# A change to a kernel

A Trainium2 kernel in raw Bass. Each change is traced through the code before it is run; then its result is given, and at the end why.

## The inputs

From the reference program:

~~~python
kernel_name = 'mk_gnn_preln_d1_gnn_r8_5bf8d1'
_drawn_inputs = setup_inputs
def setup_inputs(seed: int=0):
    np.random.seed(seed)
    _w = jnp.asarray
    def _rec_inputs():
        import jax
        import jax.numpy as jnp
        _gk = jax.random.key(seed)
        x = -0.000202 + 1 * jax.random.normal(jax.random.fold_in(_gk, 1), (12500, 128), jnp.float32)
        src = jax.random.randint(jax.random.fold_in(_gk, 2), (400000,), 0, 12500, jnp.int32)
        dst = jnp.minimum((12500 * jax.random.uniform(jax.random.fold_in(_gk, 3), (400000,)) ** 2.0).astype(jnp.int32), 99999)
        _o = jnp.argsort(dst, stable=True)
        src = src[_o]
        dst = dst[_o]
        edge_attr_64 = 0.000155561 + 1.00019 * jax.random.normal(jax.random.fold_in(_gk, 11), (400000, 64), jnp.float32)
        return (x, src, dst, edge_attr_64)
    x, src, dst, edge_attr_64 = _rec_inputs()
    def _L0_gnn_setup():
        import jax, jax.numpy as jnp
        import numpy as np
        N_NODES, N_EDGES = (6250, 75000)
        NODE_DIM, EDGE_DIM = (128, 64)
        H, HD = (4, 32)
        key = jax.random.key(seed)
        k = jax.random.split(key, 6)
        node_features = jax.random.normal(k[0], (N_NODES, NODE_DIM), jnp.float32)
        edge_indices = jax.random.randint(k[1], (2, N_EDGES), 0, N_NODES, jnp.int32)
        edge_features = jax.random.normal(k[2], (N_EDGES, EDGE_DIM), jnp.float32)
        W_node = jax.random.normal(k[3], (H * HD, NODE_DIM), jnp.float32) / np.sqrt(NODE_DIM).astype(np.float32)
        W_edge = jax.random.normal(k[4], (H * HD, EDGE_DIM), jnp.float32) / np.sqrt(EDGE_DIM).astype(np.float32)
        a = jax.random.normal(k[5], (H, 3 * HD), jnp.float32)
        return {'node_features': node_features, 'edge_indices': edge_indices, 'edge_features': edge_features, 'W_node': W_node, 'W_edge': W_edge, 'a': a}
    _L0_gnn_all = _L0_gnn_setup()
    _L0_gnn_in = {k: v for k, v in _L0_gnn_all.items() if k in ('W_node', 'W_edge', 'a')}
    del _L0_gnn_all
    return {'x': x, 'src': src, 'dst': dst, 'edge_attr_64': edge_attr_64, 'L0_gnn_W_node': _L0_gnn_in['W_node'], 'L0_gnn_W_edge': _L0_gnn_in['W_edge'], 'L0_gnn_a': _L0_gnn_in['a']}
def setup_inputs(seed=0):
    import zlib
    import numpy as np
    out = dict(_drawn_inputs(seed))
    spreads = {}
    factors = {}
    for name, (base, spread) in spreads.items():
        noise = np.random.default_rng([zlib.crc32(name.encode()), seed]).standard_normal(out[name].shape)
        drawn = base * np.exp(spread * noise) if base else spread * noise
        out[name] = jnp.asarray(drawn.astype(out[name].dtype))
    for name, factor in factors.items():
        out[name] = (out[name] * factor).astype(out[name].dtype)
    return out
~~~

## The kernel

This version passes the check below. Parts that the changes do not touch are left out, as marked.

~~~python
from contextlib import ExitStack
import concourse.bass as bass
from concourse import mybir
F32 = mybir.dt.float32
I32 = mybir.dt.int32
ALU = mybir.AluOpType
ACT = mybir.ActivationFunctionType
AX_X = mybir.AxisListType.X
P = 128
CHUNK = 25
SLOTS = CHUNK + 1
GROUP = 7
OUT_GROUP = 14
EPS = 1e-5
SLOPE = 0.2
def gnn_kernel(nc, x, src, dst_runs, dst, run_heads, run_edges, feats, w_node, w_node_t, w_edge, a_cols, out):
    E, N, D = dst.shape[0] * dst.shape[1], out.shape[0], out.shape[1]
    H = 4
    HD = D // H
    FE = w_edge.shape[1]
    RUN = E // P
    T = RUN // CHUNK
    PAIRS = SLOTS // 2
    KT = N // P
    HW = HD + 1
    W = H * HW
    RW = W + H
    HEADS, HEAD = run_heads.shape[1], dst.shape[1]
    assert RUN == T * CHUNK and T % 2 == 1 and N == KT * P and KT % (2 * GROUP) == 0
    table = nc.dram_tensor("table", (N, W), F32).ap()
    tgt_table = nc.dram_tensor("tgt_table", (N, H), F32).ap()
    first_edge = nc.dram_tensor("first_edge", (N, 1), I32).ap()
    seeds = nc.dram_tensor("seeds", (E + N, H), F32).ap()
    running = nc.dram_tensor("running", (E + P, RW), F32).ap()
    table_v = table.rearrange("(p k) w -> p k w", p=P)
    tgt_table_v = tgt_table.rearrange("(p k) h -> p (k h)", p=P)
    first_edge_v = first_edge.rearrange("(p k) o -> p (k o)", p=P)
    seeds_v = seeds[0:E, :].rearrange("(p c) h -> p (c h)", p=P)
# ... lines 39 to 41 left out
    with ExitStack() as ctx:
        def sb(name, shape, dt=F32):
            return ctx.enter_context(nc.sbuf_tensor(name, shape, dt))
        def sem(name):
            return ctx.enter_context(nc.semaphore(name))
        wn = sb("wn", [P, D])
        we2 = sb("we2", [P, 2, FE])
        ac = sb("ac", [P, 3])
        ab = sb("ab", [P, 3, H])
        wc = sb("wc", [P, RW])
        wscore = sb("wscore", [P, 2, H])
        ident = sb("ident", [P, P])
        ones = sb("ones", [P, P])
        node_i = sb("node_i", [P, KT + 1], I32)
        node_id = sb("node_id", [P, KT + 1])
        heads_i = sb("heads_i", [P, HEADS], I32)
        heads_f = sb("heads_f", [P, HEADS])
        junk = sb("junk", [P, HEADS])
        junk2 = sb("junk2", [P, HEAD])
        piece = sb("piece", [P, KT])
        piece_i = sb("piece_i", [P, 2, GROUP], I32)
        below = sb("below", [P, KT])
        half_id = sb("half_id", [P, KT])
        fe = sb("fe", [P, KT + 1])
        fe_i = sb("fe_i", [P, KT], I32)
        deg = sb("deg", [P, KT])
        some = sb("some", [P, KT])
        none_n = sb("none_n", [P, KT])
        spare = sb("spare", [P, KT])
# ... lines 71 to 82 left out
        ht = sb("ht", [P, GROUP * D])
        tab = sb("tab", [P, 2, GROUP, RW])
# ... lines 85 to 117 left out
        probe_rows = [dump[:, :, :, :].rearrange("p b c w -> p (b c w)")[:, 0:GROUP * HEAD].rearrange("p (i e) -> p i e", e=HEAD),
                      sums[:, :, :, :, :].rearrange("p b h w s -> p (b h w s)")[:, 0:GROUP * HEAD].rearrange("p (i e) -> p i e", e=HEAD)]
        probe_rows = [r.bitcast(I32) for r in probe_rows]
        zeros = fade_w[:, :, :, :, :].rearrange("p b h w s -> p (b h w s)")[:, 0:RUN * H // 2]
        def as_groups(buffer, width):
            return buffer[:, 0:2 * OUT_GROUP * width].rearrange("p (b k w) -> p b k w", b=2, k=OUT_GROUP)
# ... lines 124 to 138 left out
        banks = ctx.enter_context(nc.psum_tensor("banks", [P, 8, 512], F32))
        def pair(name):
            return [sem(f"{name}{b}") for b in range(2)]
        heads_in, weights_in, edges_in = sem("heads_in"), sem("weights_in"), sem("edges_in")
        zeros_set, seeds_zeroed = sem("zeros_set"), sem("seeds_zeroed")
        node_iota, ident_zero, ident_set, ones_set, ids_ready = sem("node_iota"), sem("ident_zero"), sem("ident_set"), sem("ones_set"), sem("ids_ready")
        cleared, spread_a, vectors, weights_ready = sem("cleared"), sem("spread_a"), sem("vectors"), sem("weights_ready")
        shifted, held = sem("shifted"), sem("held")
        located, pool_past, dve_past = sem("located"), sem("pool_past"), sem("dve_past")
        counted, pieces, piece_ready, probe_in, probed = sem("counted"), sem("pieces"), sem("piece_ready"), pair("probe_in"), sem("probed")
        x_in, x_stats, x_aggr, x_var, x_dev, x_rstd, x_normed = pair("x_in"), sem("x_stats"), sem("x_aggr"), sem("x_var"), sem("x_dev"), sem("x_rstd"), sem("x_normed")
        transposed, ht_ready, projected, tab_ready, table_out, tgt_kept = pair("transposed"), sem("ht_ready"), sem("projected"), sem("tab_ready"), pair("table_out"), sem("tgt_kept")
        tgt_out, node_step, nodes_placed, first_out = sem("tgt_out"), sem("node_step"), sem("nodes_placed"), sem("first_out")
        edge_step, tail_diag, tail_spread, same_ready, tail_ready, tail_end_in, tail_step = (
            sem("edge_step"), sem("tail_diag"), sem("tail_spread"), sem("same_ready"), sem("tail_ready"), sem("tail_end_in"), sem("tail_step"))
        run_seed_in, staged, seed_out, seeds_ready = sem("run_seed_in"), sem("staged"), pair("seed_out"), sem("seeds_ready")
        src_in, dstc_in, seed_in, feat_in, rows_in = pair("src_in"), pair("dstc_in"), pair("seed_in"), pair("feat_in"), pair("rows_in")
        carries, scores_ready, kept, seeded, tgt_filled, added, scored, leaked, floored, topped = (
            sem("carries"), sem("scores_ready"), sem("kept"), sem("seeded"), sem("tgt_filled"), sem("added"), sem("scored"), sem("leaked"),
# ... lines 158 to 168 left out
        block = ctx.enter_context(nc.Block())
        def at_least(eng, s, value):
            if not (isinstance(value, int) and value <= 0):
                eng.wait_ge(s, value)
        def pairwise(eng, n, step, lagging=None, lag=1):
            def both(t, b, before):
                step(t, b, before)
                if lagging and not (isinstance(t, int) and t < lag):
                    if lag == 1:
                        lagging(t - 1, 1 - b, before if b else before - 1)
                    else:
                        lagging(t - 2, b, before - 1)
            peeled = 2 + n % 2
            for t in range(peeled):
                both(t, t % 2, t // 2)
            with eng.Fori(0, (n - peeled) // 2) as j:
                for i in range(2):
                    both(peeled + 2 * j + i, (peeled + i) % 2, (peeled + i) // 2 + j)
            if lagging:
                for t in range(n - lag, n):
                    lagging(t, t % 2, t // 2)
        NG = KT // GROUP
        NO = KT // OUT_GROUP
        assert NG % 2 == 0 and NO % 2 == 1
        @block.sync
        def _(sp):
            sp.dma_start(heads_i[:, :], run_heads).then_inc(heads_in, 16)
            sp.dma_start(wn[:, :], w_node).then_inc(weights_in, 16)
            sp.dma_start(wc[:, 0:W].rearrange("p (h w) -> p h w", h=H)[:, :, 0:HD],
                         w_node_t.rearrange("p (h w) -> p h w", h=H)).then_inc(weights_in, 16)
            for half in range(2):
                sp.dma_start(we2[:, half, :], w_edge).then_inc(weights_in, 16)
            sp.dma_start(ac[:, :], a_cols).then_inc(weights_in, 16)
            sp.dma_start(re_i[:, :], run_edges).then_inc(edges_in, 16)
            sp.wait_ge(zeros_set, 1)
            for half in range(2):
                sp.dma_start(seeds_v[:, half * (RUN * H // 2):(half + 1) * (RUN * H // 2)], zeros).then_inc(seeds_zeroed, 16)
            def load_x(g, b, before):
                at_least(sp, transposed[b], before)
                sp.dma_start(xg[:, b, :, :], x_v[:, bass.ds(g * (GROUP * D), GROUP * D)].rearrange("p (k d) -> p k d", k=GROUP)).then_inc(x_in[b], 16)
            def store_rows(g, b, before):
                sp.wait_ge(tab_ready, g + 1)
                sp.dma_start(table_v[:, bass.ds(g * GROUP, GROUP), :], tab[:, b, :, 0:W]).then_inc(table_out[b], 16)
            def load_inputs(t, b):
                sp.dma_start(src_c[:, b, :], src[:, bass.ds(t * CHUNK, CHUNK)]).then_inc(src_in[b], 16)
                sp.dma_start(dst_c[:, b, :], dst_runs[:, bass.ds(t * CHUNK, SLOTS)]).then_inc(dstc_in[b], 16)
                sp.dma_start(feat_c[:, b, :, :].rearrange("p i e -> p (i e)"), feats[bass.ds(t * P, P), :]).then_inc(feat_in[b], 16)
            pairwise(sp, NG, load_x, store_rows, lag=2)
            for b in range(2):
                load_inputs(b, b)
            sp.wait_ge(tgt_kept, NG)
            sp.dma_start(tgt_table_v, tgt_all[:, :, :].rearrange("p k h -> p (k h)")).then_inc(tgt_out, 16)
            sp.wait_ge(located, 1)
            sp.dma_start(fe[0:P - 1, KT:KT + 1], fe[1:P, 0:1]).then_inc(shifted, 16)
            sp.wait_ge(nodes_placed, 1)
            sp.dma_start(first_edge_v, fe_i[:, :]).then_inc(first_out, 16)
            sp.wait_ge(run_seed_in, 16)
            for b in range(2):
                sp.wait_ge(seed_out[b], 16 * GROUP * NG // 2)
            sp.dma_start(seeds_v[:, 0:H], run_seed[:, :]).then_inc(seeds_ready, 16)
            sp.wait_ge(seeds_ready, 16)
            def store_running(t, b, before):
                sp.wait_ge(dump_ready, t + 1)
                sp.dma_start(running_v[:, bass.ds(t * (CHUNK * RW), CHUNK * RW)],
                             dump[:, b, :, :].rearrange("p c w -> p (c w)")).then_inc(dumped[b], 16)
            def load_chunk(t, b, before):
                at_least(sp, terms_ready, t - 1)
                if not isinstance(t, int) or t >= 2:
                    load_inputs(t, b)
                sp.dma_start(seed_c[:, b, :, :], seeds_v[:, bass.ds(t * (CHUNK * H), CHUNK * H)].rearrange("p (c h) -> p c h", h=H)).then_inc(seed_in[b], 16)
            pairwise(sp, T, load_chunk, store_running, lag=2)
            def load_x_again(g, b, before):
                at_least(sp, y_ready, g - 1)
                sp.dma_start(x_g[:, b, :, :], x_v[:, bass.ds(g * (OUT_GROUP * D), OUT_GROUP * D)].rearrange("p (k d) -> p k d", k=OUT_GROUP)).then_inc(xg_in[b], 16)
            def store_y(g, b, before):
                sp.wait_ge(y_ready, g + 1)
                sp.dma_start(out_v[:, bass.ds(g * (OUT_GROUP * D), OUT_GROUP * D)], y_g[:, b, :, :].rearrange("p k d -> p (k d)")).then_inc(y_out[b], 16)
            sp.wait_ge(terms_ready, T)
            pairwise(sp, NO, load_x_again, store_y, lag=2)
            sp.wait_ge(y_out[0], 16 * ((NO + 1) // 2))
            sp.wait_ge(y_out[1], 16 * (NO // 2))
        @block.gpsimd
        def _(pool):
            def gather(to, rows_of, idx):
                return pool.indirect_dma_start(to, None, rows_of, bass.IndirectOffsetOnAxis(ap=idx, axis=0))
            def scatter(rows_of, idx, values):
                return pool.indirect_dma_start(rows_of, bass.IndirectOffsetOnAxis(ap=idx, axis=0), values, None)
            pool.iota(node_i[:, :], pattern=[[1, KT + 1]], base=0, channel_multiplier=KT).then_inc(node_iota, 1)
            pool.iota(run_spare_i[:, :], pattern=[[0, 1]], base=E, channel_multiplier=1).then_inc(node_iota, 1)
            pool.memset(ident[:, :], 0.0).then_inc(ident_zero, 1)
            pool.memset(ones[:, :], 1.0).then_inc(ones_set, 1)
            pool.wait_ge(ident_zero, 1)
            pool.affine_select(out=ident[:, :], in_=ident[:, :], compare_op=ALU.not_equal, fill=1.0, base=0,
                               pattern=[[-1, P]], channel_multiplier=1).then_inc(ident_set, 1)
            def probe(s, b, before):
                at_least(pool, probed, GROUP * (s - 1))
                pool.wait_ge(piece_ready, s + 1)
                pool.sem_inc(pool_past, 1)
                for i in range(GROUP):
                    gather(probe_rows[b][:, i, :], dst, piece_i[:, b, i:i + 1]).then_inc(probe_in[b], 16)
            pairwise(pool, NG, probe)
            def place_seeds():
                pool.wait_ge(edges_in, 16)
                pool.wait_ge(tgt_out, 16)
                gather(run_seed[:, :], tgt_table, re_i[:, 0:1]).then_inc(run_seed_in, 16)
                pool.wait_ge(seeds_zeroed, 32)
                def scatter_seeds(g, b, before):
                    pool.wait_ge(staged, 2 * g + 2)
                    pool.sem_inc(pool_past, 1)
                    for i in range(GROUP):
                        scatter(seeds, seed_idx[:, b, i:i + 1], seed_val[:, b, i, :]).then_inc(seed_out[b], 16)
                pairwise(pool, NG, scatter_seeds)
                pool.wait_ge(first_out, 16)
                pool.wait_ge(tail_ready, 1)
                gather(tail_end_i[:, :], first_edge, tail_next_i[:, :]).then_inc(tail_end_in, 16)
            for b in range(2):
                pool.wait_ge(table_out[b], 16 * NG // 2)
            def gather_chunk(t, b, before):
                pool.wait_ge(src_in[b], 16 * (before + 1))
                pool.sem_inc(pool_past, 1)
                for c in range(CHUNK):
                    gather(rows[:, b, c, :], table, src_c[:, b, c:c + 1]).then_inc(rows_in[b], 16)
            def gather_and_seed(t, b, before):
                gather_chunk(t, b, before)
                if isinstance(t, int) and t == 0:
                    place_seeds()
            pairwise(pool, T, gather_and_seed)
            pool.wait_ge(dumped[0], 16 * ((T + 1) // 2))
            pool.wait_ge(dumped[1], 16 * (T // 2))
            pool.wait_ge(tail_step, 3)
            gather(tail_row[:, :], running[0:E, :], tail_last_i[:, :]).then_inc(tail_row_in, 16)
            pool.wait_ge(merged_ready, 1)
            scatter(running, tail_put_i[:, :], merged[:, :]).then_inc(merged_out, 16)
            pool.wait_ge(merged_out, 16)
            def gather_last(g, b, before):
                pool.wait_ge(last_staged, g + 1)
                at_least(pool, y_ready, g - 1)
                pool.sem_inc(pool_past, 1)
                for i in range(OUT_GROUP):
                    gather(fin_rows[:, b, i, :], running[0:E, :], last_idx[:, b, i:i + 1]).then_inc(fin_in[b], 16)
            pairwise(pool, NO, gather_last)
        @block.tensor
        def _(pe):
            pe.wait_ge(weights_in, 16 * 5)
            pe.wait_ge(spread_a, H)
            pe.matmul(banks[:, 7, 0:2 * H], wn[:, :], ab[:, 0:2, :].rearrange("p j h -> p (j h)"), start=True, stop=True).then_inc(vectors, 1)
            pe.matmul(banks[:, 7, 2 * H:3 * H], we2[:, :, :].rearrange("p a f -> p (a f)"), ab[:, 2, :], start=True, stop=True).then_inc(vectors, 1)
            pe.wait_ge(tail_diag, 1)
            pe.wait_ge(ones_set, 1)
            pe.matmul(banks[:, 6, 0:P], ones[:, :], diag[:, 0, :], start=True, stop=True).then_inc(tail_spread, 1)
            pe.wait_ge(ident_set, 1)
            pe.wait_ge(weights_ready, 3)
            pe.wait_ge(same_ready, 1)
            def project(g, b, before):
                pe.wait_ge(x_normed, g + 1)
                at_least(pe, ht_ready, 2 * g)
                for i in range(GROUP):
                    last = pe.transpose(banks[:, 2 * b + i // 4, (i % 4) * P:(i % 4 + 1) * P], xg[:, b, i, :], ident[:, :])
                last.then_inc(transposed[b], 1)
                pe.wait_ge(ht_ready, 2 * g + 2)
                at_least(pe, tab_ready, g)
                for i in range(GROUP):
                    last = pe.matmul(banks[:, 4 + i // 2, (i % 2) * RW:(i % 2 + 1) * RW], ht[:, i * P:(i + 1) * P], wc[:, :],
                                     start=True, stop=True)
                last.then_inc(projected, 1)
            pairwise(pe, NG, project)
            pe.wait_ge(tab_ready, NG)
            def score_chunk(t, b, before):
                pe.wait_ge(feat_in[b], 16 * (before + 1))
                for i in range(PAIRS):
                    last = pe.matmul(banks[:, b, i * 2 * H:(i + 1) * 2 * H], feat_c[:, b, i, :],
                                     wscore[:, :, :].rearrange("p a h -> p (a h)"), start=True, stop=True)
                last.then_inc(scores_ready, 1)
            pairwise(pe, T, score_chunk)
            pe.wait_ge(gmax_diag, 1)
            pe.matmul(banks[:, 2, :], ones[:, :], diag[:, :, :].rearrange("p h q -> p (h q)"), start=True, stop=True).then_inc(gmax_spread, 1)
            pe.wait_ge(tail_scaled, 1)
            pe.matmul(banks[:, 3, 0:W], same[:, :], tail_s[:, :, :].rearrange("p h w -> p (h w)"), start=True, stop=True).then_inc(tail_sums, 1)
        @block.scalar
        def _(act):
            def count_piece(s, b, before):
                act.wait_ge(probe_in[b], 16 * GROUP * (before + 1))
                for i in range(GROUP):
                    at_least(act, probed, s * GROUP + i)
                    act.activation(junk2[:, :], probe_rows[b][:, i, :], ACT.Sign, bias=half_id[:, bass.ds(s * GROUP + i, 1)], scale=-1.0,
                                   accum_out=below[:, bass.ds(s * GROUP + i, 1)]).then_inc(probed, 1)
            def deviation(g, b, before):
                act.wait_ge(x_var, g + 1)
                act.activation(dev[:, :], var[:, :], ACT.Sqrt).then_inc(x_dev, 1)
            def relu(g, b, before):
                act.wait_ge(transposed[b], before + 1)
                at_least(act, projected, g)
                flat = banks[:, 2 * b:2 * b + 2, :].rearrange("p a n -> p (a n)")
                act.activation(ht[:, 0:4 * P], flat[:, 0:4 * P], ACT.Relu).then_inc(ht_ready, 1)
                act.activation(ht[:, 4 * P:GROUP * P], flat[:, 4 * P:GROUP * P], ACT.Relu).then_inc(ht_ready, 1)
            def relu_and_count(g, b, before):
                relu(g, b, before)
                count_piece(g, b, before)
            pairwise(act, NG, deviation, relu_and_count)
            act.wait_ge(nodes_placed, 3)
            act.wait_ge(tgt_kept, NG)
            def stage_seeds(g, b, before):
                at_least(act, seed_out[b], 16 * GROUP * before)
                act.activation(seed_idx[:, b, :], seed_at[:, bass.ds(g * GROUP, GROUP)], ACT.Copy).then_inc(staged, 1)
                act.activation(seed_val[:, b, :, :], tgt_all[:, bass.ds(g * GROUP, GROUP), :], ACT.Copy).then_inc(staged, 1)
            pairwise(act, NG, stage_seeds)
            def exps(t, b):
                act.wait_ge(expo_ready, t + 1)
                act.activation(expd[:, :, :, :], expo[:, :, :, :], ACT.Exp).then_inc(exps_ready, 1)
            def widen(t, b):
                act.wait_ge(fade_ready, t + 1)
                at_least(act, summed, t - 1)
                act.activation(fade_w[:, b, :, :, :], fade[:, b, :, None, :].to_broadcast([P, H, HW, SLOTS]), ACT.Copy).then_inc(fade_wide, 1)
            def carry(t, b):
                act.wait_ge(summed, t)
                act.activation(terms[:, :, :, 0], sums[:, 1 - b, :, :, CHUNK], ACT.Copy).then_inc(carried, 1)
            def empty(t, b, before):
                act.wait_ge(summed, t + 1)
                at_least(act, dumped[b], 16 * before)
                act.activation(dump[:, b, :, 0:W].rearrange("p c (h w) -> p h w c", h=H), sums[:, b, :, :, 1:SLOTS], ACT.Copy)
                act.activation(dump[:, b, :, W:RW].rearrange("p c h -> p h c"), top[:, b, :, 1:SLOTS], ACT.Copy).then_inc(dump_ready, 1)
            def weights(t, b, before):
                exps(t, b)
                widen(t, b)
                if not (isinstance(t, int) and t == 0):
                    carry(t, b)
            pairwise(act, T, weights, empty)
            act.wait_ge(tail_max, 1)
            act.activation(ge[:, :, :], gd[:, :, :], ACT.Exp).then_inc(tail_scale, 1)
            def stage_last(g, b, before):
                at_least(act, fin_in[b], 16 * OUT_GROUP * before)
                act.activation(last_idx[:, b, :], last_at[:, bass.ds(g * OUT_GROUP, OUT_GROUP)], ACT.Copy).then_inc(last_staged, 1)
            def fin_exps(g, b, before):
                act.wait_ge(fin_exp_in, g + 1)
                act.activation(d1[:, :, :], fin_top[:, :, :], ACT.Exp, scale=-1.0).then_inc(fin_exp, 1)
            pairwise(act, NO, stage_last, fin_exps)
        @block.vector
        def _(dve):
            dve.wait_ge(heads_in, 16)
            dve.tensor_copy(heads_f[:, :], heads_i[:, :]).then_inc(ids_ready, 1)
            dve.wait_ge(node_iota, 2)
            dve.tensor_copy(run_spare[:, :], run_spare_i[:, :])
            dve.tensor_copy(node_id[:, :], node_i[:, :]).then_inc(ids_ready, 1)
            dve.tensor_scalar(half_id[:, :], node_i[:, 0:KT], -0.5, None, ALU.add)
            dve.memset(ab[:, :, :], 0.0).then_inc(cleared, 1)
            dve.memset(wscore[:, :, :], 0.0).then_inc(cleared, 1)
            dve.memset(zeros, 0.0).then_inc(zeros_set, 1)
            dve.wait_ge(ids_ready, 2)
            def find_piece(s, b, before):
                for i in range(GROUP):
                    at_least(dve, counted, s * GROUP + i)
                    dve.tensor_scalar(junk[:, :], heads_f[:, :], node_id[:, bass.ds(s * GROUP + i, 1)], None, ALU.is_lt, ALU.add,
                                      accum_out=piece[:, bass.ds(s * GROUP + i, 1)]).then_inc(counted, 1)
                dve.wait_ge(counted, (s + 1) * GROUP)
                at = bass.ds(s * GROUP, GROUP)
                dve.tensor_scalar(piece[:, at], piece[:, at], -1.0, 0.0, ALU.add, ALU.max).then_inc(pieces, 1)
                dve.wait_ge(pieces, s + 1)
                at_least(dve, probe_in[b], 16 * GROUP * before)
                dve.tensor_copy(piece_i[:, b, :], piece[:, at]).then_inc(piece_ready, 1)
            dve.wait_ge(cleared, 2)
            dve.wait_ge(weights_in, 16 * 5)
            for h in range(H):
                dve.tensor_copy(ab[HD * h:HD * (h + 1), :, h], ac[HD * h:HD * (h + 1), :]).then_inc(spread_a, 1)
            dve.wait_ge(vectors, 2)
            dve.tensor_copy(wc[:, 0:W].rearrange("p (h w) -> p h w", h=H)[:, :, HD], banks[:, 7, 0:H])
            dve.tensor_copy(wc[:, W:RW], banks[:, 7, H:2 * H]).then_inc(weights_ready, 1)
            for half in range(2):
                dve.tensor_copy(wscore[FE * half:FE * (half + 1), half, :], banks[FE * half:FE * (half + 1), 7, 2 * H:3 * H]).then_inc(weights_ready, 1)
            step = 0
            def link(s, ins):
                nonlocal step
                step += 1
                ins.then_inc(s, 1)
                dve.wait_ge(s, step)
# ... lines 443 to 451 left out
            link(edge_step, dve.tensor_tensor(rep[:, :], bt[:, 3:4], cont[:, :], ALU.mult))
            dve.tensor_scalar(tail_next_i[:, :], re[:, 1:2], 1.0, None, ALU.add).then_inc(tail_ready, 1)
            dve.wait_ge(ident_set, 1)
            dve.tensor_scalar(diag[:, 0, :], ident[:, :], tail_id[:, 0:1], None, ALU.mult).then_inc(tail_diag, 1)
            dve.wait_ge(tail_spread, 1)
            dve.tensor_scalar(same[:, :], banks[:, 6, 0:P], tail_id[:, 0:1], None, ALU.is_equal).then_inc(same_ready, 1)
            def normalize(g, b, before):
                dve.wait_ge(x_in[b], 16 * (before + 1))
                for i in range(GROUP):
                    last = dve.bn_stats(st[:, i, :], xg[:, b, i, :])
                last.then_inc(x_stats, 1)
                dve.wait_ge(x_stats, g + 1)
                dve.sem_inc(dve_past, 1)
                for i in range(GROUP):
                    last = dve.bn_aggr(mv[:, i, :], st[:, i, :])
                last.then_inc(x_aggr, 1)
                dve.wait_ge(x_aggr, g + 1)
                dve.tensor_scalar(var[:, :], mv[:, :, 1], EPS, None, ALU.add).then_inc(x_var, 1)
                dve.wait_ge(x_dev, g + 1)
                dve.reciprocal(rstd[:, :], dev[:, :]).then_inc(x_rstd, 1)
                dve.wait_ge(x_rstd, g + 1)
                for i in range(GROUP):
                    last = dve.tensor_scalar(xg[:, b, i, :], xg[:, b, i, :], mv[:, i, 0:1], rstd[:, i:i + 1], ALU.subtract, ALU.mult)
                last.then_inc(x_normed, 1)
            def take_rows(g, b, before):
                dve.wait_ge(projected, g + 1)
                at_least(dve, table_out[b], 16 * before)
                dve.tensor_copy(tab[:, b, 0:GROUP - 1, :].rearrange("p (a i) w -> p a (i w)", i=2), banks[:, 4:7, 0:2 * RW])
                dve.tensor_copy(tab[:, b, GROUP - 1, :], banks[:, 7, 0:RW]).then_inc(tab_ready, 1)
                dve.wait_ge(tab_ready, g + 1)
                dve.tensor_scalar(tgt_all[:, bass.ds(g * GROUP, GROUP), :], tab[:, b, :, W:RW], 1.0, None, ALU.mult).then_inc(tgt_kept, 1)
            def find_and_normalize(t, b, before):
                find_piece(t, b, before)
                normalize(t, b, before)
            pairwise(dve, NG, find_and_normalize, take_rows)
            step = 0
            link(node_step, dve.memset(fe[:, KT:KT + 1], float(E)))
            dve.wait_ge(probed, KT)
            link(node_step, dve.tensor_scalar(below[:, :], below[:, :], 0.5, HEAD / 2, ALU.mult, ALU.add))
            dve.scalar_tensor_tensor(fe[:, 0:KT], piece[:, :], float(HEAD), below[:, :], ALU.mult, ALU.add).then_inc(located, 1)
            dve.wait_ge(shifted, 16)
            link(node_step, dve.tensor_tensor(deg[:, :], fe[:, 1:KT + 1], fe[:, 0:KT], ALU.subtract))
            link(node_step, dve.tensor_scalar(some[:, :], deg[:, :], 0.0, None, ALU.is_gt))
# ... lines 495 to 497 left out
            link(node_step, dve.tensor_tensor(seed_at[:, :], seed_at[:, :], some[:, :], ALU.mult))
            dve.tensor_copy(fe_i[:, :], fe[:, 0:KT]).then_inc(nodes_placed, 1)
            dve.tensor_tensor(seed_at[:, :], seed_at[:, :], spare[:, :], ALU.add).then_inc(nodes_placed, 1)
            dve.tensor_scalar(last_at[:, :], fe[:, 1:KT + 1], -1.0, 0.0, ALU.add, ALU.max).then_inc(nodes_placed, 1)
            dve.memset(keep[:, :, 0], 0.0)
            for b in range(2):
# ... lines 504 to 508 left out
            def scan(dst_ap, factors, plus, combine):
                return dve.tensor_tensor_scan(dst_ap, factors, plus, 0.0, ALU.mult, combine)
            def flat(ap):
                return ap.rearrange("p h s -> p (h s)")
            def flat4(ap):
                return ap.rearrange("p h w s -> p (h w s)")
            def chunk(t, b, before):
                at_least(dve, summed, t)
                dve.wait_ge(dstc_in[b], 16 * (before + 1))
                dve.tensor_tensor(keep[:, :, 1:SLOTS], dst_c[:, b, None, 1:SLOTS].to_broadcast([P, H, CHUNK]),
                                  dst_c[:, b, None, 0:CHUNK].to_broadcast([P, H, CHUNK]), ALU.is_equal).then_inc(kept, 1)
                dve.wait_ge(seed_in[b], 16 * (before + 1))
                dve.tensor_copy(seed_s[:, :, 0], tgt_s[:, :, CHUNK])
                dve.tensor_copy(seed_s[:, :, 1:SLOTS], seed_c[:, b, :, :].rearrange("p c h -> p h c")).then_inc(seeded, 1)
                dve.wait_ge(seeded, t + 1)
                dve.wait_ge(kept, t + 1)
                scan(flat(tgt_s[:, :, :]), flat(keep[:, :, :]), flat(seed_s[:, :, :]), ALU.add).then_inc(tgt_filled, 1)
                dve.wait_ge(tgt_filled, t + 1)
                dve.wait_ge(scores_ready, t + 1)
                dve.tensor_tensor(att[:, :, :], banks[:, b, 0:CHUNK * H].rearrange("p (c h) -> p h c", h=H), tgt_s[:, :, 1:SLOTS], ALU.add).then_inc(added, 1)
                dve.wait_ge(added, t + 1)
                dve.wait_ge(rows_in[b], 16 * CHUNK * (before + 1))
                rows_h = rows[:, b, :, :].rearrange("p c (h w) -> p h w c", h=H)
                dve.tensor_tensor(att[:, :, :], att[:, :, :], rows_h[:, :, HD, :], ALU.add).then_inc(scored, 1)
                dve.wait_ge(scored, t + 1)
                dve.scalar_tensor_tensor(att[:, :, :], att[:, :, :], SLOPE, att[:, :, :], ALU.mult, ALU.max).then_inc(leaked, 1)
                dve.wait_ge(leaked, t + 1)
                dve.tensor_copy(att_s[:, :, 0], top[:, 1 - b, :, CHUNK])
                dve.tensor_scalar(att_s[:, :, 1:SLOTS], att[:, :, :], 0.0, None, ALU.max).then_inc(floored, 1)
                dve.wait_ge(floored, t + 1)
                at_least(dve, dump_ready, t - 1)
                scan(flat(top[:, b, :, :]), flat(keep[:, :, :]), flat(att_s[:, :, :]), ALU.max).then_inc(topped, 1)
                dve.wait_ge(topped, t + 1)
                dve.tensor_tensor(expo[:, 0, :, :], keep[:, :, 1:SLOTS], top[:, b, :, 0:CHUNK], ALU.mult).then_inc(faded, 1)
# ... lines 543 to 546 left out
                dve.wait_ge(exps_ready, t + 1)
                dve.scalar_tensor_tensor(expd[:, 0, :, :], expo[:, 0, :, :], 0.0, expd[:, 0, :, :], ALU.is_ge, ALU.max).then_inc(held, 1)
                dve.wait_ge(held, t + 1)
                dve.scalar_tensor_tensor(fade[:, b, :, 1:SLOTS], expd[:, 0, :, :], 1.0, keep[:, :, 1:SLOTS], ALU.min, ALU.mult).then_inc(fade_ready, 1)
                at_least(dve, summed, t)
                dve.wait_ge(fade_ready, t + 1)
                dve.tensor_tensor(terms[:, :, :, 1:SLOTS], rows_h, expd[:, 1, :, None, :].to_broadcast([P, H, HW, CHUNK]), ALU.mult).then_inc(terms_ready, 1)
                dve.wait_ge(terms_ready, t + 1)
                dve.wait_ge(fade_wide, t + 1)
                at_least(dve, carried, t)
                at_least(dve, dump_ready, t - 1)
                scan(flat4(sums[:, b, :, :, :]), flat4(fade_w[:, b, :, :, :]), flat4(terms[:, :, :, :]), ALU.add).then_inc(summed, 1)
            pairwise(dve, T, chunk)
            dve.wait_ge(tail_end_in, 16)
# ... lines 561 to 565 left out
            dve.wait_ge(topped, T)
            dve.tensor_tensor(diag[:, :, :], ident[:, None, :].to_broadcast([P, H, P]), top[:, 0, :, CHUNK:SLOTS].to_broadcast([P, H, P]), ALU.mult).then_inc(gmax_diag, 1)
            dve.wait_ge(gmax_spread, 1)
            link(tail_step, dve.tensor_tensor(mask4[:, :, :], banks[:, 2, :].rearrange("p (h q) -> p h q", h=H), same[:, None, :].to_broadcast([P, H, P]), ALU.mult))
# ... lines 570 to 572 left out
            dve.tensor_tensor(gd[:, 0, :], top[:, 0, :, CHUNK], merged[:, W:RW], ALU.subtract)
            dve.tensor_tensor(gd[:, 1, :], tail_row[:, W:RW], merged[:, W:RW], ALU.subtract).then_inc(tail_max, 1)
            dve.wait_ge(tail_scale, 1)
            dve.wait_ge(summed, T)
            dve.tensor_tensor(tail_s[:, :, :], sums[:, 0, :, :, CHUNK], ge[:, 0, :, None].to_broadcast([P, H, HW]), ALU.mult).then_inc(tail_scaled, 1)
            row_h = tail_row[:, 0:W].rearrange("p (h w) -> p h w", h=H)
            link(tail_step, dve.tensor_tensor(row_h, row_h, ge[:, 1, :, None].to_broadcast([P, H, HW]), ALU.mult))
            dve.wait_ge(tail_sums, 1)
            dve.tensor_tensor(merged[:, 0:W], banks[:, 3, 0:W], tail_row[:, 0:W], ALU.add).then_inc(merged_ready, 1)
            def finish(g, b, before):
                dve.wait_ge(fin_in[b], 16 * OUT_GROUP * (before + 1))
                fin_h = fin_rows[:, b, :, 0:W].rearrange("p k (h w) -> p k h w", h=H)
                at = bass.ds(g * OUT_GROUP, OUT_GROUP)
                dve.tensor_copy(fin_top[:, :, :], fin_rows[:, b, :, W:RW]).then_inc(fin_exp_in, 1)
                dve.wait_ge(fin_exp, g + 1)
                dve.tensor_tensor(d2[:, :, :], d1[:, :, :], none_n[:, at, None].to_broadcast([P, OUT_GROUP, H]), ALU.mult).then_inc(fin_step, 1)
                dve.wait_ge(fin_step, 4 * g + 1)
                dve.tensor_tensor(d2[:, :, :], d2[:, :, :], fin_h[:, :, :, HD], ALU.add).then_inc(fin_step, 1)
                dve.wait_ge(fin_step, 4 * g + 2)
                dve.reciprocal(d2[:, :, :], d2[:, :, :]).then_inc(fin_step, 1)
                dve.wait_ge(fin_step, 4 * g + 3)
                dve.tensor_tensor(d2[:, :, :], d2[:, :, :], some[:, at, None].to_broadcast([P, OUT_GROUP, H]), ALU.mult).then_inc(fin_step, 1)
                dve.wait_ge(fin_step, 4 * g + 4)
                at_least(dve, y_out[b], 16 * before)
                y_h = y_g[:, b, :, :].rearrange("p k (h w) -> p k h w", h=H)
                dve.tensor_tensor(y_h, fin_h[:, :, :, 0:HD], d2[:, :, :, None].to_broadcast([P, OUT_GROUP, H, HD]), ALU.mult).then_inc(fin_free, 1)
                dve.wait_ge(fin_free, g + 1)
                dve.wait_ge(xg_in[b], 16 * (before + 1))
                dve.tensor_tensor(y_g[:, b, :, :], y_g[:, b, :, :], x_g[:, b, :, :], ALU.add).then_inc(y_ready, 1)
            pairwise(dve, NO, finish)
def kernel(**inputs):
# ... lines 604 to 606 left out
    x, src, dst = (np.asarray(inputs[n]) for n in ("x", "src", "dst"))
    feats = np.asarray(inputs["edge_attr_64"])
    w_node, w_edge, a = (np.asarray(inputs[f"L0_gnn_{n}"]) for n in ("W_node", "W_edge", "a"))
# ... lines 610 to 613 left out
    heads = edges // 625
# ... lines 615 to 617 left out
    dst_runs = np.full((P, run + 1), -1, dst.dtype)
    dst_runs[:, 1:] = dst.reshape(P, run)
    run_edges = np.full((P + 2, 5), -1, dst.dtype)
# ... lines 621 to 623 left out
    cols = np.zeros((P, chunks, SLOTS, fe), feats.dtype)
    cols[:, :, :CHUNK] = feats.reshape(P, chunks, CHUNK, fe)
    feats_t = cols.reshape(P, chunks, SLOTS // 2, 2, fe).transpose(1, 3, 4, 2, 0).reshape(chunks * 2 * fe, -1)
    n_heads, hd = a.shape[0], a.shape[1] // 3
    arrays = {
        "x": x_rows,
        "src": src.reshape(P, run),
        "dst_runs": dst_runs,
        "dst": dst.reshape(heads, -1),
        "run_heads": np.broadcast_to(dst.reshape(heads, -1)[:, 0], (P, heads)),
        "run_edges": run_edges[:P],
        "feats": feats_t,
        "w_node": w_node,
        "w_node_t": w_node.T,
        "w_edge": w_edge,
        "a_cols": a.reshape(n_heads, 3, hd).transpose(0, 2, 1).reshape(n_heads * hd, 3),
    }
    arrays = {n: np.ascontiguousarray(v) for n, v in arrays.items()}
    nc = bacc.Bacc("TRN2", target_bir_lowering=False, num_devices=1)
    args = {n: nc.dram_tensor(f"in_{n}", v.shape, mybir.dt.from_np(v.dtype), kind="ExternalInput").ap() for n, v in arrays.items()}
    out = nc.dram_tensor("out", (padded, d), F32, kind="ExternalOutput").ap()
# ... lines 645 to 648 left out
~~~

## The check

Each version is built for the chip and then run in the instruction-level simulator with its race detector on. The run must end, and the outputs must be finite and agree with the reference within bounds. A version can fail by a data race, a semaphore race, a deadlock, NaN or inf, wrong values, a read of memory that it has not written, or a refusal by the build. The simulator fills memory that was never written with NaN and refuses most reads of bytes that still belong to an earlier tile.

## Change 1, to the kernel above

~~~diff
--- before.py
+++ after.py
@@ -2,6 +2,7 @@
 import concourse.bass as bass
 from concourse import mybir
 F32 = mybir.dt.float32
+BF16 = mybir.dt.bfloat16
 I32 = mybir.dt.int32
 ALU = mybir.AluOpType
 ACT = mybir.ActivationFunctionType
@@ -13,7 +14,7 @@
 OUT_GROUP = 14
 EPS = 1e-5
 SLOPE = 0.2
-def gnn_kernel(nc, x, src, dst_runs, dst, run_heads, run_edges, feats, w_node, w_node_t, w_edge, a_cols, out):
+def gnn_kernel(nc, x, src, dst_runs, dst, heads, run_edges, feats, w_node, w_node_t, w_edge, a_cols, out):
     E, N, D = dst.shape[0] * dst.shape[1], out.shape[0], out.shape[1]
     H = 4
     HD = D // H
@@ -25,8 +26,9 @@
     HW = HD + 1
     W = H * HW
     RW = W + H
-    HEADS, HEAD = run_heads.shape[1], dst.shape[1]
-    assert RUN == T * CHUNK and T % 2 == 1 and N == KT * P and KT % (2 * GROUP) == 0
+    HEADS, HEAD = dst.shape
+    QT = HEADS // P
+    assert HEADS == QT * P and RUN == T * CHUNK and T % 2 == 1 and N == KT * P and KT % (2 * GROUP) == 0
     table = nc.dram_tensor("table", (N, W), F32).ap()
     tgt_table = nc.dram_tensor("tgt_table", (N, H), F32).ap()
     first_edge = nc.dram_tensor("first_edge", (N, 1), I32).ap()
@@ -54,10 +56,13 @@
         ones = sb("ones", [P, P])
         node_i = sb("node_i", [P, KT + 1], I32)
         node_id = sb("node_id", [P, KT + 1])
-        heads_i = sb("heads_i", [P, HEADS], I32)
-        heads_f = sb("heads_f", [P, HEADS])
-        junk = sb("junk", [P, HEADS])
-        junk2 = sb("junk2", [P, HEAD])
+        group_i = sb("group_i", [P, GROUP, P], I32)
+        group_id = sb("group_id", [P, GROUP, P])
+        heads_i = sb("heads_i", [P, QT], I32)
+        head = sb("head", [P, 2, QT])
+        past = sb("past", [P, QT, GROUP, P], BF16)
+        ones_b = sb("ones_b", [P, 1], BF16)
+        signs = sb("signs", [P, 2, HEAD])
         piece = sb("piece", [P, KT])
         piece_i = sb("piece_i", [P, 2, GROUP], I32)
         below = sb("below", [P, KT])
@@ -145,7 +150,7 @@
         cleared, spread_a, vectors, weights_ready = sem("cleared"), sem("spread_a"), sem("vectors"), sem("weights_ready")
         shifted, held = sem("shifted"), sem("held")
         located, pool_past, dve_past = sem("located"), sem("pool_past"), sem("dve_past")
-        counted, pieces, piece_ready, probe_in, probed = sem("counted"), sem("pieces"), sem("piece_ready"), pair("probe_in"), sem("probed")
+        heads_moved, compared, pieces_summed, pieces, piece_ready, probe_in, probed = sem("heads_moved"), sem("compared"), sem("pieces_summed"), sem("pieces"), sem("piece_ready"), pair("probe_in"), sem("probed")
         x_in, x_stats, x_aggr, x_var, x_dev, x_rstd, x_normed = pair("x_in"), sem("x_stats"), sem("x_aggr"), sem("x_var"), sem("x_dev"), sem("x_rstd"), sem("x_normed")
         transposed, ht_ready, projected, tab_ready, table_out, tgt_kept = pair("transposed"), sem("ht_ready"), sem("projected"), sem("tab_ready"), pair("table_out"), sem("tgt_kept")
         tgt_out, node_step, nodes_placed, first_out = sem("tgt_out"), sem("node_step"), sem("nodes_placed"), sem("first_out")
@@ -192,7 +197,7 @@
         assert NG % 2 == 0 and NO % 2 == 1
         @block.sync
         def _(sp):
-            sp.dma_start(heads_i[:, :], run_heads).then_inc(heads_in, 16)
+            sp.dma_start(heads_i[:, :], heads).then_inc(heads_in, 16)
             sp.dma_start(wn[:, :], w_node).then_inc(weights_in, 16)
             sp.dma_start(wc[:, 0:W].rearrange("p (h w) -> p h w", h=H)[:, :, 0:HD],
                          w_node_t.rearrange("p (h w) -> p h w", h=H)).then_inc(weights_in, 16)
@@ -254,6 +259,7 @@
             def scatter(rows_of, idx, values):
                 return pool.indirect_dma_start(rows_of, bass.IndirectOffsetOnAxis(ap=idx, axis=0), values, None)
             pool.iota(node_i[:, :], pattern=[[1, KT + 1]], base=0, channel_multiplier=KT).then_inc(node_iota, 1)
+            pool.iota(group_i[:, :, :], pattern=[[1, GROUP], [KT, P]], base=0, channel_multiplier=0).then_inc(node_iota, 1)
             pool.iota(run_spare_i[:, :], pattern=[[0, 1]], base=E, channel_multiplier=1).then_inc(node_iota, 1)
             pool.memset(ident[:, :], 0.0).then_inc(ident_zero, 1)
             pool.memset(ones[:, :], 1.0).then_inc(ones_set, 1)
@@ -320,6 +326,12 @@
             pe.wait_ge(weights_ready, 3)
             pe.wait_ge(same_ready, 1)
             def project(g, b, before):
+                pe.wait_ge(compared, g + 1)
+                at_least(pe, pieces, g)
+                for i in range(GROUP):
+                    for q in range(QT):
+                        last = pe.matmul(banks[:, 7, RW + i:RW + i + 1], past[:, q, i, :], ones_b[:, :], start=(q == 0), stop=(q == QT - 1))
+                last.then_inc(pieces_summed, 1)
                 pe.wait_ge(x_normed, g + 1)
                 at_least(pe, ht_ready, 2 * g)
                 for i in range(GROUP):
@@ -349,8 +361,8 @@
             def count_piece(s, b, before):
                 act.wait_ge(probe_in[b], 16 * GROUP * (before + 1))
                 for i in range(GROUP):
-                    at_least(act, probed, s * GROUP + i)
-                    act.activation(junk2[:, :], probe_rows[b][:, i, :], ACT.Sign, bias=half_id[:, bass.ds(s * GROUP + i, 1)], scale=-1.0,
+                    at_least(act, probed, s * GROUP + i - 1)
+                    act.activation(signs[:, (b + i) % 2, :], probe_rows[b][:, i, :], ACT.Sign, bias=half_id[:, bass.ds(s * GROUP + i, 1)], scale=-1.0,
                                    accum_out=below[:, bass.ds(s * GROUP + i, 1)]).then_inc(probed, 1)
             def deviation(g, b, before):
                 act.wait_ge(x_var, g + 1)
@@ -361,10 +373,10 @@
                 flat = banks[:, 2 * b:2 * b + 2, :].rearrange("p a n -> p (a n)")
                 act.activation(ht[:, 0:4 * P], flat[:, 0:4 * P], ACT.Relu).then_inc(ht_ready, 1)
                 act.activation(ht[:, 4 * P:GROUP * P], flat[:, 4 * P:GROUP * P], ACT.Relu).then_inc(ht_ready, 1)
-            def relu_and_count(g, b, before):
+            def deviation_and_relu(g, b, before):
+                deviation(g, b, before)
                 relu(g, b, before)
-                count_piece(g, b, before)
-            pairwise(act, NG, deviation, relu_and_count)
+            pairwise(act, NG, deviation_and_relu, count_piece)
             act.wait_ge(nodes_placed, 3)
             act.wait_ge(tgt_kept, NG)
             def stage_seeds(g, b, before):
@@ -405,8 +417,10 @@
         @block.vector
         def _(dve):
             dve.wait_ge(heads_in, 16)
-            dve.tensor_copy(heads_f[:, :], heads_i[:, :]).then_inc(ids_ready, 1)
-            dve.wait_ge(node_iota, 2)
+            dve.tensor_copy(head[:, 0, :], heads_i[:, :]).then_inc(ids_ready, 1)
+            dve.memset(ones_b[:, :], 1.0)
+            dve.wait_ge(node_iota, 3)
+            dve.tensor_copy(group_id[:, :, :], group_i[:, :, :])
             dve.tensor_copy(run_spare[:, :], run_spare_i[:, :])
             dve.tensor_copy(node_id[:, :], node_i[:, :]).then_inc(ids_ready, 1)
             dve.tensor_scalar(half_id[:, :], node_i[:, 0:KT], -0.5, None, ALU.add)
@@ -414,14 +428,17 @@
             dve.memset(wscore[:, :, :], 0.0).then_inc(cleared, 1)
             dve.memset(zeros, 0.0).then_inc(zeros_set, 1)
             dve.wait_ge(ids_ready, 2)
+            def compare(s, b, before):
+                at_least(dve, heads_moved, s)
+                at_least(dve, pieces_summed, s)
+                for q in range(QT):
+                    last = dve.tensor_scalar(past[:, q, :, :], group_id[:, :, :], head[:, b, q:q + 1], None, ALU.is_gt)
+                last.then_inc(compared, 1)
+                dve.tensor_scalar(head[:, 1 - b, :], head[:, b, :], -float(GROUP), None, ALU.add).then_inc(heads_moved, 1)
             def find_piece(s, b, before):
-                for i in range(GROUP):
-                    at_least(dve, counted, s * GROUP + i)
-                    dve.tensor_scalar(junk[:, :], heads_f[:, :], node_id[:, bass.ds(s * GROUP + i, 1)], None, ALU.is_lt, ALU.add,
-                                      accum_out=piece[:, bass.ds(s * GROUP + i, 1)]).then_inc(counted, 1)
-                dve.wait_ge(counted, (s + 1) * GROUP)
+                dve.wait_ge(pieces_summed, s + 1)
                 at = bass.ds(s * GROUP, GROUP)
-                dve.tensor_scalar(piece[:, at], piece[:, at], -1.0, 0.0, ALU.add, ALU.max).then_inc(pieces, 1)
+                dve.tensor_scalar(piece[:, at], banks[:, 7, RW:RW + GROUP], -1.0, 0.0, ALU.add, ALU.max).then_inc(pieces, 1)
                 dve.wait_ge(pieces, s + 1)
                 at_least(dve, probe_in[b], 16 * GROUP * before)
                 dve.tensor_copy(piece_i[:, b, :], piece[:, at]).then_inc(piece_ready, 1)
@@ -481,8 +498,9 @@
                 dve.wait_ge(tab_ready, g + 1)
                 dve.tensor_scalar(tgt_all[:, bass.ds(g * GROUP, GROUP), :], tab[:, b, :, W:RW], 1.0, None, ALU.mult).then_inc(tgt_kept, 1)
             def find_and_normalize(t, b, before):
+                compare(t, b, before)
+                normalize(t, b, before)
                 find_piece(t, b, before)
-                normalize(t, b, before)
             pairwise(dve, NG, find_and_normalize, take_rows)
             step = 0
             link(node_step, dve.memset(fe[:, KT:KT + 1], float(E)))
@@ -630,7 +648,7 @@
         "src": src.reshape(P, run),
         "dst_runs": dst_runs,
         "dst": dst.reshape(heads, -1),
-        "run_heads": np.broadcast_to(dst.reshape(heads, -1)[:, 0], (P, heads)),
+        "heads": dst.reshape(heads, -1)[:, 0].reshape(-1, P).T,
         "run_edges": run_edges[:P],
         "feats": feats_t,
         "w_node": w_node,
~~~

### Trace

1. The hunks, in order.
   - `BF16` is defined.
   - The argument `run_heads` becomes `heads`. `HEADS, HEAD = dst.shape`, `QT = HEADS // P`, and an assert is added.
   - Buffers `heads_f`, `junk`, `junk2` go. `group_i`, `group_id`, `head`, `past`, `ones_b`, `signs` come, and `heads_i` shrinks.
   - `counted` is replaced by `heads_moved`, `compared`, `pieces_summed`.
   - The SP load of `heads_i` takes the new array, and Pool gains one iota (`node_iota` +1).
   - PE `project` gains 7×QT matmuls into bank 7, columns RW..RW+6.
   - ACT `count_piece` alternates `signs`. `relu` moves before the lag and `count_piece` stays lagging.
   - The DVE preamble gains a memset and a copy, and `node_iota` is awaited at 3. `compare` is new, `find_piece` reads PSUM, and the order becomes compare, normalize, find_piece.
   - The host array `heads` is [P, QT].

2. Shapes. E = 400000 and `heads = edges // 625` gives HEADS = 640, HEAD = 625, QT = 5; 640 = 5·128 holds. N must be KT·128 with KT a multiple of 14; 12500 nodes pad to KT = 98, so NG = 14, RW = 136. The host expression is (640,) → (5,128) → transposed (128,5), which matches `heads_i` [P, 5]. The parameter keeps its place and the key has its name.

3. Space. Removed: 4·(640+640+640+625) = 10180 B. Added: 3584 + 3584 + 20 + 40 + 8960 + 2 + 5000 = 21190 B. Growth is about 11 KB. Several buffers are left out, so no total can be formed; the large printed users (dump 27200, sums 27456, fade_w 27456, rows probably 26400) leave room below 208 KiB.

4. Are the values the same? `group_i` is i + 98·m, identical on every partition. At step s, `past` is 1 where i + 98m > head − 7s, that is head < 98m + 7s + i, the old `is_lt` against `node_id`. The matmul contracts the 128 partitions of heads, and q = 0..4 accumulates. Output partition m, column i, holds the count of all 640 heads below node 98m + 7s + i. 0 and 1 are exact in bf16 and the sum is fp32, at most 640. Then −1, max 0, as before. The values agree.

5. Accumulation in bank 7. For each i, q = 0 has start, q = 1..4 do not, and no other matmul is issued between. The Trainium skill's PSUM page says `first_mm` clears bits of the whole bank but not data, so finished column 136 survives the start at column 137. Projection at i = 6 then starts on columns 0..135 of bank 7; columns 136..142 keep data. The pieces matmuls of step g also clear the bits over unread projection g−1; its data stays. Nothing later accumulates onto those columns without a start.

6. Do the new DVE reads have writers first? `head[:, 0]` and `node_id` increment `ids_ready`, awaited at 2. `group_id` lies between them on the DVE queue after `node_iota` 3, which needs all three iotas. Is its completion covered by a later instruction's increment? It is followed by two copies, and the wait is on the later one; completion in queue order on this strict FIFO engine covers it. `ones_b` likewise precedes `compared`, which PE awaits. `past` is bf16 [128,128] as stationary, `ones_b` [128,1] as moving, and the output [128,1] is fp32 in one bank. All are legal.

7. `compare` reuse. Step 0: both waits are skipped; head[0] is read, past written, `compared` 1, head[1] written, `heads_moved` 1. Step 1: `heads_moved` ≥ 1, and `pieces_summed` ≥ 1 means PE has read `past`. Head[0] is rewritten here; its readers were compare(0), covered by `pieces_summed`, and the head update itself, covered by `heads_moved`. Step 13 waits 13 and 13. Each counter has one incrementing engine.

8. `signs`. The global index is n = 7s + i, and 7 is odd, so (b+i)%2 = n%2. Activation n waits `probed` ≥ n−1, so n−2, the last user of that half, is done. For s = 0, i = 0 the value −1 is skipped. At the last trip n = 97 waits 96. DVE still waits for KT = 98.

9. Could the new order hang? Take step t. DVE compare(t) needs `pieces_summed` t, from PE at t−1. Normalize needs `x_dev` t+1; ACT stands behind relu(t−1) and count_piece(t−2). Relu(t−1) needs `transposed`, for which PE needs `x_normed` t and `pieces` t−1, both earlier on DVE. Count_piece(t−2) needs probes fed by find_piece(t−2), also earlier. Find_piece(t) needs PE's pieces matmuls, behind project(t−1), which needs `ht_ready` 2t from relu(t−1) and `tab_ready` t−1 from take_rows(t−2), already passed. Take_rows(t−1) then needs `projected` t, already due. At t = 0, find_piece needs only `compared` 1. After the loop, ACT count_piece(13) needs piece_ready 14, then stage_seeds. No cycle.

10. ACT buffers after the reordering. `ht` is rewritten by relu(g) after `projected` g. `dev` is rewritten after `x_var` g+1, which follows the previous reciprocal on DVE. Banks 2b, 2b+1 are rewritten by PE after `ht_ready` 2g. Closed.

11. Bank 7 between engines, middle trip g. PE's pieces matmuls wait `compared` g+1, issued after take_rows(g−2), which itself waited on its own `tab_ready`. `pieces` g covers the previous read of columns 136..142. Take_rows(g−1) reads bank 7 after find_piece(g), which waited for `pieces_summed` g+1. PE's projection(g) waits `at_least(pe, tab_ready, g)`; the g-th increment is in take_rows(g−1), queued behind find_piece(g). All ordered for g ≥ 1.

12. And g = 0? `at_least(pe, tab_ready, 0)` emits nothing. DVE: x_normed 1, then find_piece(0) reads `banks[:, 7, RW:RW + GROUP]`. PE: x_normed 1, seven transposes, ACT's two relus (`ht_ready` 2), six matmuls in banks 4..6, then i = 6 into bank 7, columns 0..135. No semaphore makes that last matmul follow the DVE read. The bytes are disjoint (columns 136..142 against 0..135), but the bank and quadrants are shared, and the PSUM page warns that a simultaneous access there collides even at disjoint columns. In time, `pieces_summed` 1 was normally reached before normalize ended, so the read starts directly behind the x_normed instruction, while the matmul needs transposes and two activations first. Overlap is unlikely; only a detector that orders whole banks would object.

13. Weighing. Values, accumulation, buffer reuse and progress all close. The one open place is the first trip's bank 7, a possible bank conflict with disjoint bytes and a wide gap in time; whether the detector judges by bank and order alone is not settled by the printed code. Elsewhere the riskiest new access, find_piece's PSUM read, is closed by `at_least(pe, tab_ready, g)` and `at_least(pe, pieces, g)`. The forecast is a pass, with a data race on bank 7 as the main alternative.

Verdict before the run: it passes the check (chance of passing: 60 in 100).

### Result

The version failed with a data race.

~~~text
PsumBankConflict: PSUM bank conflict (core 0): PE WRITE(banks) and the earlier DVE READ(banks) both use PSUM bank 7, partitions 0-31, and nothing orders them: the earlier instruction is DVE instruction #59 and engine PE is only synchronized with DVE instructions through #58.
Prior Instruction I-1990 : DVE TensorScalarPtr wait:S[pieces_summed]>=1 out=[dt.float32@piece_set:[[98, 128], [1, 7]]] in=[dt.float32@banks_set+3720:[[4096, 128], [1, 7]], -1, 0] op0=AluOpType.add reverse0=False op1=AluOpType.max reverse1=False apply_transpose=False is_tensor_scalar_addr=False is_scalar_tensor_tensor=False is_tensor_tensor_scan=False negate_second_output=False  update:S[pieces]++1
Current Instruction I-1230 :  PE Matmult out=[dt.float32@banks_set+3584:[[4096, 128], [1, 136]]] in=[dt.float32@wc_set:[[136, 128], [1, 136]], dt.float32@ht_set+768:[[896, 128], [1, 128]]] start_tensor_calc=True stop_tensor_calc=True tile_size=(128, 128) tile_position=(0, 0)  update:S[projected]++1
~~~

## Trying a fix

Step 12 found it: the prior `pieces_summed>=1` read at offset 3720 is `find_piece(0)`, columns 136..142 of bank 7; the current write at 3584, with `ht_set+768`, is the `i = 6` projection matmul. PE lacks a wait on `pieces` at `g + 1` before projecting.

~~~diff
--- before.py
+++ after.py
@@ -339,4 +339,5 @@
                 last.then_inc(transposed[b], 1)
                 pe.wait_ge(ht_ready, 2 * g + 2)
+                pe.wait_ge(pieces, g + 1)
                 at_least(pe, tab_ready, g)
                 for i in range(GROUP):
~~~

`pieces` g+1 is incremented by the conflicting DVE read itself, so every projection into bank 7 follows it, the first trip included. No cycle arises: `find_piece(g)` needs `pieces_summed` g+1, which PE gives earlier in `project(g)`, and ACT runs `deviation(g)` without that projection. The next `pieces` increment needs PE's next `pieces_summed`, so the wait cannot race. No space is added. The remaining risk is a later fault hidden so far in the reordered ACT work. Chance of passing: 87 in 100.

The patched version passed the check.

The pass confirms that the wait on `pieces` at `g + 1` orders the pair and brings no deadlock or second fault in the simulator; the patched version was not run on a chip. It cures the fault. For `g` of 1 and more, `at_least(pe, tab_ready, g)` already gave the order. In the first trip it gives up any overlap of the read with the six projection matmuls in banks 4 to 6. The change stays whole.

## Why change 1 failed

The deciding rule is the message's: two engines' accesses to one bank and partition group must be ordered, although the columns are disjoint. The Trainium skill's PSUM page agrees: guard by bank and quadrant, not by address. Before the change the piece counts went to SBUF through `accum_out`, so in this loop DVE read bank 7 only in `take_rows`, which `at_least(pe, tab_ready, g)` covers; the first trip had no earlier read in the loop to cover, and the reads before the loop are covered by PE's wait on `weights_ready`. On a chip an overlap would raise `PSUM_COLLISION`, but seven transposes and two activations precede the matmul, and no chip run shows whether it happens.

The trace in hindsight. Step 12 found the exact pair: "No semaphore makes that last matmul follow the DVE read." It also gave the right columns and the first trip. The error is in what followed. It argued from time ("Overlap is unlikely") and supposed that "only a detector that orders whole banks would object"; step 13 then weighed the finding as open and forecast a pass.

A race detector asks for an order, not a likely gap, and the page cited in step 12 already gives the unit as bank and quadrant, disjoint columns included. With `at_least` returning without a wait at 0, and `x_normed` incremented just before the read, the printed code leaves no ordering edge, so the fault was settled before the run.

Step 11's ordering for g of 1 and more holds: `find_piece(g)` precedes `take_rows(g-1)` on DVE.

To carry over. When a change puts a second value into a PSUM bank that another matmul writes, find the semaphore that orders each cross-engine pair by bank and quadrant, including the first trip where `at_least` emits no wait. A wide time gap is no order.
